# A change to a kernel

A Trainium2 kernel in Tile. Each change is traced through the code before it is run; then its result is given, and at the end why.

## The inputs

From the reference program:

~~~python
kernel_name = 'mk_conv_attn_hybrid_d2_conv_nhwc128_221a8e'
~~~

The reference program's inputs, by name, type and shape:

~~~text
x: float32 [4, 48, 48, 128]
L0_conv_in_proj_w: float32 [512, 128]
L0_conv_conv_w: float32 [256, 1, 3, 3]
L0_conv_conv_b: float32 [256]
L0_conv_x_proj_w: float32 [4, 40, 256]
L0_conv_dt_proj_w: float32 [4, 256, 8]
L0_conv_dt_proj_b: float32 [4, 256]
L0_conv_A_logs: float32 [1024, 16]
L0_conv_Ds: float32 [1024]
L0_conv_norm_g: float32 [256]
L0_conv_norm_b: float32 [256]
L0_conv_out_proj_w: float32 [128, 256]
L1_ffn_sigma: float32 [16]
L1_ffn_phi: float32 [4096, 16]
L1_ffn_M_u: float32 [4, 3, 128, 128]
L1_ffn_M_phi_plus: float32 [4, 16, 128, 128]
L1_ffn_M_phi_minus: float32 [4, 16, 128, 128]
L1_ffn_log_weights: float32 [4]
L1_ffn_gumbel: float32 [4]
~~~

## The kernel

This version passes the check below. Parts that the changes do not touch are left out, as marked.

~~~python
from collections import deque
from contextlib import ExitStack
import concourse.bass as bass
import concourse.tile as tile
from concourse import mybir
from concourse.masks import make_identity
from concourse._compat import with_exitstack
F32 = mybir.dt.float32
AF = mybir.ActivationFunctionType
ALU = mybir.AluOpType
AX = mybir.AxisListType
PSUM = bass.MemoryType.PSUM
DRAM = bass.MemoryType.DRAM
P = 128
B, H, W, C = 4, 48, 48, 128
L = H * W
NJ = L // 256
NT = L // P
D, NS, R, K = 256, 16, 8, 4
NH = D // P
CH = 384
NC = L // CH
NB = CH // P
RW = CH // W
KF = 16
NF = 4
LA = L // 2
SEGS = [(0, 144, 3), (144, 288, 2), (288, 576, 1), (576, 1152, 0)]
# ... lines 29 to 45 stand in the diff
    const = ctx.enter_context(tc.tile_pool(name="const", bufs=1))
    l0 = ctx.enter_context(tc.tile_pool(name="l0", bufs=1))
    st = ctx.enter_context(tc.tile_pool(name="st", bufs=1))
    dram = ctx.enter_context(tc.tile_pool(name="dram", bufs=1, space=DRAM))
    psum = ctx.enter_context(tc.tile_pool(name="psum", bufs=1, space=PSUM))
    nc.scalar.add_instruction(mybir.InstLoadActFuncSet(
        name=nc.get_next_instruction_name(), act_func_set_id=LN_EXP_SET))
    def bank(name):
        return psum.tile([P, 512], F32, tag="as", name=name, bufs=3)
    def scratch(name):
        return psum.tile([P, 512], F32, tag="da", name=name, bufs=3)
    ident = const.tile([P, P], F32, name="ident")
    make_identity(nc, ident)
    mhalf = const.tile([P, NT], F32, name="mhalf")
# ... lines 60 to 62 left out
    def transpose(dst, src, start=True, stop=True):
        n = src.shape[0]
        nc.tensor.matmul(dst, src, ident[:n, :n], is_transpose=True, start=start, stop=stop)
    def load(name, shape, src):
        t = const.tile(shape, F32, name=name)
        nc.sync.dma_start(t, src)
        return t
    win = load("win", [P, 2 * D], a["in_proj_wT"])
    cw = load("cw", [P, NH, 9], a["conv_w"].rearrange("(h p) t -> p h t", p=P))
    cb = load("cb", [P, NH], a["conv_b"].rearrange("(h p) -> p h", p=P))
    xw = load("xw", [P, NH, 2, P], a["x_proj_wT"].rearrange("(h p) q r -> p h q r", p=P))
    dtw = load("dtw", [P, 2, D], a["dt_proj"])
    A = load("A", [P, K, NH, NS], a["A_logs"].rearrange("(k h p) n -> p k h n", p=P, h=NH))
    Dk = load("Dk", [P, K, NH], a["Ds"].rearrange("(k h p) -> p k h", p=P, h=NH))
    ng = load("ng", [P, NH], a["norm_g"].rearrange("(h p) -> p h", p=P))
    nb = load("nb", [P, NH], a["norm_b"].rearrange("(h p) -> p h", p=P))
    ow = load("ow", [P, NH, C], a["out_proj_wT"].rearrange("(h p) c -> p h c", p=P))
    nc.scalar.activation(A, A, AF.Exp)
    nc.vector.tensor_scalar_mul(A, A, -1.0)
    dsum = const.tile([P, NH], F32, name="dsum")
# ... lines 83 to 88 stand in the diff
    nc.vector.memset(gmean, 0.25)
    nc.gpsimd.affine_select(gmean, gmean, pattern=[[-4, C // 4], [0, 4]], compare_op=ALU.is_ge,
                            fill=0.0, base=0, channel_multiplier=1)
    nc.gpsimd.affine_select(gmean, gmean, pattern=[[4, C // 4], [0, 4]], compare_op=ALU.is_ge,
                            fill=0.0, base=3, channel_multiplier=-1)
    gmean = gmean.rearrange("p g c -> p (g c)")
    carry = const.tile([P, NH, NS], F32, name="carry")
    xpad = [const.tile([P, RW + 2, W + 2], F32, name=f"xpad{i}") for i in range(2)]
# ... lines 97 to 103 stand in the diff
        v = t if k % 2 == 0 else t.rearrange("p h w -> p w h")
        return v[:, c * RW:(c + 1) * RW, :]
# ... lines 106 to 111 stand in the diff
    bT = [x[:, :nbt].rearrange("p (c j r n) -> p c j r n", c=NC, j=NB, r=2) for x in spare]
    duTs = [x[:, nbt + i * CH:nbt + (i + 1) * CH] for x in spare for i in range(4)]
    dAs = [st.tile([P, NJ, 2, C], F32, tag="t", name="dAs0").rearrange("p J f c -> p (J f c)"),
           st.tile([P, L + 2], F32, tag="xnT", name="dAs1"), st.tile([P, L], F32, tag="acc", name="dAs2")]
    dAs = [x[:, i * CH:(i + 1) * CH] for x in dAs for i in range(NC)]
    def take(ring):
        ring.append(ring.pop(0))
        return ring[-1]
    def on_pool(b, n, h):
        return (n, h) in (HEAD_C if b == 0 else BODY_C)
    def in_pairs(b, n):
        return n // 2 in PAIRS[b]
    def sigmoid(e, v):
# ... lines 125 to 151 stand in the diff
        nc.vector.tensor_tensor(g[:, 1:2], mv[:, 0:1], g[:, 0:1], ALU.subtract)
        nc.vector.scalar_tensor_tensor(g[:, 2:3], g[:, 1:2], g[:, 1:2], mv[:, 1:2], ALU.mult, ALU.add)
        ps = scratch(f"gv{b}")
# ... lines 155 to 163 stand in the diff
                nc.scalar.mul(dg[:, t], ident, cw[:, 0, t:t + 1])
        for c in range(NC):
# ... lines 166 to 184 stand in the diff
                else:
                    nc.vector.tensor_scalar(as3(v), windows[0], cw[:, h, 0:1], cb[:, h:h + 1], ALU.mult, ALU.add)
                    for t in range(1, 9):
                        nc.vector.scalar_tensor_tensor(as3(v), windows[t], cw[:, h, t:t + 1], as3(v),
                                                       ALU.mult, ALU.add)
                e = l0.tile([P, CH], F32, tag="e", bufs=2, name=f"se{b}_{h}_{c}")
                sigmoid(e, v)
                nc.gpsimd.tensor_tensor(xc[h][:, c * RW:(c + 1) * RW, :], as3(e), as3(v), ALU.mult)
                yield
# ... lines 194 to 197 left out
                for _ in prep(b, 0, 0, firsts[b]):
                    pass
            if b > 0 and c == 2:
                preparing = prep(b, 0, 0, firsts[b])
# ... lines 202 to 212 stand in the diff
                sigmoid(e, v)
                nc.vector.tensor_tensor(e, e, v, ALU.mult)
                nc.sync.dma_start(zs_d[:, h, c * CH:(c + 1) * CH], e)
                yield
    def x_proj(b, q, c):
        cs = slice(c * CH, (c + 1) * CH)
        ps = scratch(f"xp{b}_{q}_{c}")
        for h in range(NH):
            nc.tensor.matmul(ps[:, :CH], xw[:, h, q, :], in_order(begun[b][0][h], q, c),
                             start=(h == 0), stop=(h == NH - 1))
        xd = l0.tile([P, CH], F32, tag="yt", bufs=3, name=f"xd{b}_{q}_{c}")
        nc.scalar.activation(xd, ps[:, :CH], AF.Identity, bias=ones)
        nc.sync.dma_start(xd_d[b][q][:, cs], xd)
        if b == 0:
            ps = scratch(f"bt{b}_{q}_{c}")
# ... lines 228 to 230 left out
    def prep(b, k, c, res):
        q, r0 = k % 2, 64 * (k // 2)
        cs = slice(c * CH, (c + 1) * CH)
        xr = l0.tile([P, CH], F32, tag="xr", bufs=2, name=f"xr{b}_{k}_{c}")[r0:r0 + R + 1]
        nc.sync.dma_start(xr, xd_d[b][q][r0:r0 + R + 1, cs])
        yield
        for h in range(NH):
# ... lines 238 to 247 left out
            nc.vector.scalar_tensor_tensor(w, u, 1.0, e, ALU.subtract, ALU.subtract)
            nc.vector.tensor_tensor(w, r, w, ALU.subtract)
            dt = l0.tile([P, CH], F32, tag=f"dt{h}", bufs=2, name=f"dt{b}_{k}_{c}_{h}")
            nc.scalar.activation(dt, u, AF.Ln)
            nc.gpsimd.tensor_tensor(dt, dt, w, ALU.add)
            du = l0.tile([P, CH], F32, tag=f"du{h}", bufs=2, name=f"du{b}_{k}_{c}_{h}")
            nc.gpsimd.tensor_tensor(as3(du), as3(dt), in_order(begun[b][0][h], k, c), ALU.mult)
            res[h] = dt, du, take(duTs) if b == 0 else None
            yield
        if b == 0:
            yield
            for h in range(NH):
                ps = scratch(f"dut{b}_{k}_{c}_{h}")
                for j in range(NB):
# ... lines 262 to 276 stand in the diff
        for j in range(NB):
            stats = l0.tile([P, NH, 6], F32, tag="est", bufs=2, name=f"est{b}_{c}_{j}")
            for h in range(NH):
                nc.vector.bn_stats(stats[:, h], pl[h][:, j * P:(j + 1) * P])
            nc.vector.bn_aggr(mv[:, j], stats)
        rs = l0.tile([P, NB], F32, tag="ers", bufs=2, name=f"ers{b}_{c}")
        nc.vector.tensor_scalar_add(rs, mv[:, :, 1], 1e-5)
        nc.gpsimd.tensor_tensor(rs, rs, mhalf[:, :NB], ALU.pow)
        yield
        zs = [l0.tile([P, CH], F32, tag="e", bufs=2, name=f"zr{b}_{c}_{h}") for h in range(NH)]
        yg = []
        for h in range(NH):
            nc.sync.dma_start(zs[h], zs_d[:, h, cs])
            for j in range(NB):
                js = slice(j * P, (j + 1) * P)
                nc.vector.tensor_scalar(pl[h][:, js], pl[h][:, js], mv[:, j, 0:1], rs[:, j:j + 1],
                                        ALU.subtract, ALU.mult)
            ps = scratch(f"eb{b}_{c}_{h}")
            for j in range(NB):
                transpose(ps[:, j * P:(j + 1) * P], pl[h][:, j * P:(j + 1) * P])
            g = l0.tile([P, CH], F32, tag="u", bufs=2, name=f"yg{b}_{c}_{h}")
            nc.scalar.activation(g, ps[:, :CH], AF.Identity, scale=ng[:, h:h + 1], bias=nb[:, h:h + 1])
            nc.gpsimd.tensor_tensor(g, g, zs[h], ALU.mult)
            yg.append(g)
            yield
        ps = scratch(f"eo{b}_{c}")
        for j in range(NB):
            for h in range(NH):
                nc.tensor.matmul(ps[:, j * C:(j + 1) * C], yg[h][:, j * P:(j + 1) * P], ow[:, h, :],
                                 start=(h == 0), stop=(h == NH - 1))
        xf = xt.rearrange("p j c -> p (j c)")
        nc.vector.tensor_tensor(xf, xf, ps[:, :NB * C], ALU.add)
        nc.sync.dma_start(t_d[b].rearrange("(j p) c -> p j c", p=P)[:, rows], xt)
        yield
    ORDER = [(k, c) for k in (0, 1, 3, 2) for c in (range(NC) if k < 2 else reversed(range(NC)))]
    def unit(b, k, c, n, h, dt, du, duT, bB, bC, dB):
        name = f"{b}_{k}_{c}_{n}_{h}"
        rev = k >= 2
        first, last = (NC - 1, 0) if rev else (0, NC - 1)
# ... lines 316 to 326 left out
        nc.scalar.activation(dA, dt, AF.Exp, scale=A[:, k, h, n:n + 1])
# ... lines 328 to 342 left out
    def layer0():
        side, ahead = deque(), deque()
        def step(queue):
            while queue:
                try:
                    next(queue[0])
                    return
                except StopIteration:
                    queue.popleft()
        def finish(queue):
            while queue:
                step(queue)
        waiting, ends, side_y = [], [], [None] * NH
        def add_up(keep):
            while len(waiting) > keep:
                s, y, h, start, stop, more = waiting.pop(0)
                for j in range(NB):
                    transpose(y[:, j * P:(j + 1) * P], s[:, j * P:(j + 1) * P], start and j == 0,
# ... lines 361 to 387 stand in the diff
            next(start0)
# ... lines 389 to 403 stand in the diff
                                x_proj(b, 1, j)
                        if n == PREP:
                            preparing = prep(b, *ORDER[i + 1], ready)
                        if n >= PREP and n % 2 == 0:
                            next(preparing, None)
                        if n == NS // 2 and i + 2 == len(ORDER) and 0 < b < B - 1:
                            ahead.append(prologue(b + 1))
                    src = xd_d[b][q].rearrange("(r s n) l -> r s n l", r=2, s=4)[rev, 2:, n, c * CH:(c + 1) * CH]
                    bB = dB = None
                    if b == 0 and n in HEAD_PE:
                        dB = st.tile([P, NB, P], F32, tag="U", bufs=5, name=f"dB{b}_{k}_{c}_{n}")
                        for j in range(NB):
                            nc.scalar.mul(dB[:, j], ident, bT[q][:, c, j, rev, n:n + 1])
# ... lines 417 to 423 stand in the diff
                        pair = in_pairs(b, n)
                        if pair and n % 2 == 0:
                            held[h] = s
                            continue
                        if pair:
                            nc.gpsimd.tensor_tensor(held[h], held[h], s, ALU.add)
# ... lines 430 to 442 stand in the diff
            finish(ahead)
            done[0] = b + 1
            if b == 0:
                for _ in prologue(1):
                    yield 0.002
    def weights():
        sm = lambda n, w: st.tile([P, w], F32, tag=f"w_{n}", name=n)
# ... lines 450 to 454 left out
        nc.vector.tensor_scalar(lg, lg, m[:, 0:1], None, ALU.subtract)
# ... lines 456 to 462 left out
        for i in range(NF):
            nc.vector.tensor_tensor(hard[:, i:i + 1], hard[:, i:i + 1], m[:, 1:2], ALU.mult)
            nc.vector.tensor_tensor(m[:, 1:2], m[:, 1:2], hard[:, i:i + 1], ALU.subtract)
        nc.vector.tensor_sub(wts, hard, lg)
        nc.vector.tensor_add(wts, wts, lg)
        sg, quarter = sm("sg", KF), sm("quarter", KF)
        nc.sync.dma_start(sg, a["sigma"].partition_broadcast(P))
        nc.vector.memset(quarter, 0.25)
        nc.gpsimd.tensor_tensor(sg, sg, quarter, ALU.pow)
        ws = st.tile([P, KF, NF], F32, tag="w_ws", name="ws")
        for i in range(NF):
            nc.vector.tensor_scalar_mul(ws[:, :, i], sg, wts[:, i:i + 1])
# ... lines 475 to 499 stand in the diff
            for i in range(1, NF):
                nc.vector.scalar_tensor_tensor(dst[:, i], src[:, i], w[:, i:i + 1], dst[:, i - 1],
                                               ALU.mult, ALU.add)
        for k in range(KF):
            mp, ms = (st.tile([P, TT], F32, tag="tt", bufs=4, name=f"{x}{k}")[:, :2 * NF * C].rearrange(
# ... lines 505 to 507 left out
            nc.gpsimd.tensor_tensor(ms[:, 0], mp[:, 0], mp[:, 1], ALU.add)
            nc.gpsimd.tensor_tensor(ms[:, 1], mp[:, 0], mp[:, 1], ALU.subtract)
            G = st.tile([P, 2, NF, C], F32, tag="G", bufs=2, name=f"Gw{k}")
            for q in range(2):
                mix(G[:, q], ms[:, q], ws[:, k])
            nc.sync.dma_start(G_d[k], G)
            yield
        for j in range(3):
            mu = st.tile([P, TT], F32, tag="tt", bufs=4, name=f"mu{j}")[:, :NF * C].rearrange("p (i e) -> p i e", i=NF)
            nc.sync.dma_start(mu, a["M_u"][:, j].rearrange("i d e -> d i e"))
            G = st.tile([P, 2, NF, C], F32, tag="G", bufs=2, name=f"Gu{j}")
# ... lines 519 to 522 left out
    GT = 2 * GJ
    def norm_tokens(name, src, dst, g):
        s3, d3 = (t.rearrange("p J f c -> p (J f) c")[:, g * GT:(g + 1) * GT] for t in (src, dst))
        stats = st.tile([P, GT, 6], F32, tag="ln_st", bufs=2, name=f"{name}_st{g}")
# ... lines 527 to 535 left out
    def begin1(b, g):
        if b not in norms:
            norms[b] = (st.tile([P, NJ, 2, C], F32, tag="t", name=f"t{b}"),
                        st.tile([P, NJ, 2, C], F32, tag="xn", bufs=2, name=f"xn{b}"),
                        st.tile([P, L + 2], F32, tag="xnT", name=f"xnT{b}"))
        t, xn, xnT = norms[b]
# ... lines 542 to 553 left out
    def attention(b, t, xn, xnT):
        xn, tf = (x.rearrange("p J f c -> p (J f) c") for x in (xn, t))
        sums = st.tile([P, NT, NC + 1], F32, tag="sums", name=f"sums{b}")
        oT = st.tile([P, L], F32, tag="acc", name=f"oT{b}")
        for c in range(NC):
# ... lines 559 to 561 left out
            for m in range(NT + 1):
# ... lines 563 to 565 left out
                    p = st.tile([P, CH], F32, tag="U", bufs=5, name=f"p{b}_{c}_{m}")
# ... lines 567 to 570 left out
                yield 1.28
            nc.scalar.copy(oT[:, cs], po[:, :CH])
        nc.vector.tensor_reduce(sums[:, :, NC:], sums[:, :, :NC], AX.X, ALU.add)
        nc.vector.reciprocal(sums[:, :, NC], sums[:, :, NC])
        for c in range(NC):
            ps = bank(f"otr{b}_{c}")
            for j in range(NB):
                transpose(ps[:, j * P:(j + 1) * P], oT[:, (c * NB + j) * P:(c * NB + j + 1) * P])
            for j in range(NB):
                m = c * NB + j
                nc.vector.scalar_tensor_tensor(tf[:, m], ps[:, j * P:(j + 1) * P], sums[:, m, NC:], tf[:, m],
                                               ALU.mult, ALU.add)
            yield 0.32
# ... lines 584 to 657 stand in the diff
        uT = st.tile([P, L + 2], F32, tag="xnT", name=f"uT{b}").rearrange("p (f a) -> p f a", f=2)
        nc.vector.memset(uT[:, :, 0:1], 0.0)
        for g in range(NJ // GJ):
            norm_tokens(f"u{b}", t, u, g)
            for J in range(g * GJ, (g + 1) * GJ):
                ps = bank(f"utr{b}_{J}")
                for f in range(2):
                    transpose(ps[:, f * P:(f + 1) * P], u[:, J, f, :])
                nc.scalar.copy(uT[:, :, 1 + J * P:1 + (J + 1) * P], ps[:, :256].rearrange("c (f p) -> c f p", f=2))
            yield 0.64
        acc = st.tile([P, 2, LA], F32, tag="acc", name=f"acc{b}")
        Gu = [st.tile([P, 2, NF, C], F32, tag="G", bufs=2, name=f"Gu{b}_{i}") for i in range(2)]
        nc.sync.dma_start(Gu[0], Gu_d[:, 0:2])
        nc.sync.dma_start(Gu[1][:, 0], Gu_d[:, 2])
        for f in range(2):
            for c in range(LA // CH):
                c0 = c * CH
                ps = bank(f"ar{b}_{f}_{c}")
                for j in range(NB):
                    transpose(ps[:, j * P:(j + 1) * P], t[:, c * NB + j, f, :], start=(j == 0), stop=False)
                for lo, hi, s in segments(c0, c0 + CH):
                    for j in range(3):
                        g, back = (f + j) % 2, (j + 1 - f) // 2
                        nc.tensor.matmul(ps[:, lo - c0:hi - c0], Gu[j // 2][:, j % 2, s, :],
                                         uT[:, g, 1 + lo - back:1 + hi - back], start=False,
# ... lines 683 to 727 stand in the diff
                            yield 10.0
# ... lines 729 to 762 stand in the diff
            while done[0] <= b:
                yield None
            if b not in norms:
                for g in range(NJ // GJ):
                    for _ in begin1(b, g):
                        yield b
            t, xn, xnT = norms[b]
            w = 0.0
            for i, x in enumerate(attention(b, t, xn, xnT)):
# ... lines 772 to 774 left out
                yield b + w / T1
# ... lines 776 to 792 left out
    for _ in second:
        pass
def kernel(**inputs):
# ... lines 796 to 799 left out
    l0, l1 = "L0_conv_", "L1_ffn_"
# ... lines 801 to 809 left out
    phi = np.zeros((KF, 2, LA + P), np.float32)
# ... lines 811 to 841 left out
~~~

## The check

Each version is built for the chip and then run in the instruction-level simulator with its race detector on. The run must end, and the outputs must be finite and agree with the reference within bounds. A version can fail by a data race, a semaphore race, a deadlock, NaN or inf, wrong values, a read of memory that it has not written, or a refusal by the build. The simulator fills memory that was never written with NaN and refuses most reads of bytes that still belong to an earlier tile. Tile gives a tile its slot at its first write; tiles of one tag take their slots in the order in which the code first writes them, while other ready work may be reordered; a deadlock over slots is found when the kernel is built. The race detector takes semaphore waits and drains, with what follows from them, as order. Queue order serves between TensorE's matmuls and transposes, except in the row-tile case below; on another engine it does not order a compute instruction's write after an earlier compute instruction's read, whatever the distance. It also counts as data races, when nothing orders them, two engines on one PSUM bank and 32-partition quadrant, reads included; two matmuls from different row tiles of one tiling mode into one bank and quadrant; and two Pool instructions in which different Q7 cores both read or both write the same 16 partitions, the cores being counted from each operand's start partition. A wait on an engine's compute instruction covers its earlier compute instructions. Most reads of SBUF or PSUM bytes last written under another tensor's name are refused, padding included.

## Change 1, to the kernel above

~~~diff
--- before.py
+++ after.py
@@ -29,17 +29,23 @@
 LN_EXP_SET = 6
 SHIFT = -64.0
 RATE = 0.7
-TT = LA + 1
-SB = 12
+NCB = 5
+NEAR = 2 * CH + 1
+FAR = 2 * NCB * (P + 1)
+TT = FAR + CH + 1
+SB = 10
 HEAD_PE = {n for n in range(NS) if n % 8 not in (0, 3, 6)}
 HEAD_C = {(n, 1) for n in range(NS) if n % 8 != 7}
 BODY_C = set()
 PAIRS = [set(), set(), {0, 2, 4, 6}, {0, 2, 4, 6}]
 FAST = {(3, k) for k in range(0, KF, 2)} | {(2, k) for k in range(10, KF, 2)}
-AHEAD = 3
+AHEAD = 6
 TAPS_PE = 2
+ZSTEP = 16
+YBACK = 10
 PREP = 2
-LAG = 9
+NBC = 5
+LAG = 7
 @with_exitstack
 def hybrid_kernel(ctx: ExitStack, tc: tile.TileContext, a: dict, out: bass.AP):
     nc = tc.nc
@@ -83,6 +89,9 @@
     nc.vector.tensor_add(dsum, Dk[:, 0], Dk[:, 1])
     nc.vector.tensor_add(dsum, dsum, Dk[:, 2])
     nc.vector.tensor_add(dsum, dsum, Dk[:, 3])
+    skip = const.tile([P, NH, P], F32, name="skip")
+    for h in range(NH):
+        nc.vector.tensor_scalar_mul(skip[:, h], ident, dsum[:, h:h + 1])
     ones = const.tile([P, 1], F32, name="ones")
     nc.vector.tensor_add(ones, ident[:, R:R + 1], ident[:, 64 + R:65 + R])
     gmean = const.tile([P, C // 4, 4], F32, name="gmean")
@@ -97,7 +106,8 @@
     for t in xpad:
         nc.vector.memset(t, 0.0)
     t_d = [dram.tile([L, C], F32, name=f"t{b}") for b in range(B)]
-    comb_d = dram.tile([KF * 2, 12, 2 * P], F32, name="comb_d")
+    comb_d = dram.tile([KF * 2, 3 * NCB, 2 * P], F32, name="comb_d")
+    y_d = [dram.tile([L, D], F32, name=f"y{i}_d") for i in range(3)]
     G_d = dram.tile([KF, P, 2, NF, C], F32, name="G_d")
     Gu_d = dram.tile([P, 3, NF, C], F32, name="Gu_d")
     def in_order(t, k, c):
@@ -106,6 +116,7 @@
     def as3(t):
         return t.rearrange("p (r w) -> p r w", w=W)
     begun, firsts, xd_d, done, norms = {}, {}, {}, [0], {}
+    later = deque()
     spare = [st.tile([P, NJ, 2, C], F32, tag="xn", bufs=2, name=f"spare{q}").rearrange("p J f c -> p (J f c)")
              for q in range(2)]
     nbt = NC * NB * 2 * NS
@@ -125,27 +136,33 @@
         nc.scalar.activation(e, v, AF.Exp, scale=-1.0)
         nc.scalar.activation(e, e, AF.Ln, bias=1.0)
         nc.scalar.activation(e, e, AF.Exp, scale=-1.0)
+    def x_columns(b, lo, hi, space, name):
+        n = (hi - lo) * W
+        J = 3 if n == CH else 4
+        xt = l0.tile([P, 4, C], F32, tag="xt", bufs=2, name=f"x{name}{b}_{lo}")[:n // J, :J]
+        nc.sync.dma_start(xt, a["x"][b, lo * W:hi * W].rearrange("(j p) c -> p j c", p=n // J))
+        ps = space(f"xtr{name}{b}_{lo}")
+        for j in range(J):
+            transpose(ps[:, j * n // J:(j + 1) * n // J], xt[:, j])
+        return ps[:, :n]
+    def x_normed(b, g, *rows):
+        ps = x_columns(b, *rows)
+        x = l0.tile([P, (RW + 2) * W], F32, tag="xn", bufs=2, name=f"xn{rows[-1]}{b}_{rows[0]}")[:, :ps.shape[1]]
+        nc.scalar.activation(x, ps, AF.Identity, scale=g[:, 3:4], bias=g[:, 4:5])
+        return x
     def prologue(b):
         zs_d = dram.tile([P, NH, L], F32, tag="zs", bufs=2, name=f"zs{b}")
         xc = [l0.tile([P, H, W], F32, tag=f"xc{h}", name=f"xc{b}_{h}") for h in range(NH)]
         begun[b] = xc, zs_d
         firsts[b] = {}
         xd_d[b] = [dram.tile([P, L], F32, tag=f"xd{q}", bufs=2, name=f"xd{b}_{q}") for q in range(2)]
-        xT = l0.tile([P, L], F32, tag="xT", name=f"xT{b}")
-        src = a["x"][b].rearrange("(j p) c -> p j c", p=P)
         stats = l0.tile([P, NC, 6], F32, tag="gst", name=f"gst{b}")
         for c in range(NC):
-            xt = l0.tile([P, NB, C], F32, tag="xt", bufs=2, name=f"xt{b}_{c}")
-            nc.sync.dma_start(xt, src[:, c * NB:(c + 1) * NB])
-            ps = scratch(f"xtr{b}_{c}")
-            for j in range(NB):
-                transpose(ps[:, j * P:(j + 1) * P], xt[:, j])
-            nc.scalar.copy(xT[:, c * CH:(c + 1) * CH], ps[:, :CH])
-            nc.vector.bn_stats(stats[:, c], xT[:, c * CH:(c + 1) * CH])
+            nc.vector.bn_stats(stats[:, c], x_columns(b, c * RW, (c + 1) * RW, scratch, "s"))
             yield
         mv = l0.tile([P, 2], F32, tag="gmv", name=f"gmv{b}")
         nc.vector.bn_aggr(mv, stats)
-        g = l0.tile([P, 4], F32, tag="gg", name=f"gg{b}")
+        g = l0.tile([P, 5], F32, tag="gg", name=f"gg{b}")
         ps = scratch(f"gm{b}")
         nc.tensor.matmul(ps[:, 0:1], gmean, mv[:, 0:1], start=True, stop=True)
         nc.vector.tensor_copy(g[:, 0:1], ps[:, 0:1])
@@ -155,9 +172,9 @@
         nc.tensor.matmul(ps[:, 0:1], gmean, g[:, 2:3], start=True, stop=True)
         nc.vector.tensor_scalar_add(g[:, 3:4], ps[:, 0:1], 1e-5)
         nc.gpsimd.tensor_tensor(g[:, 3:4], g[:, 3:4], mhalf[:, 0:1], ALU.pow)
-        nc.vector.tensor_scalar(xT, xT, g[:, 0:1], g[:, 3:4], ALU.subtract, ALU.mult)
+        nc.vector.tensor_scalar(g[:, 4:5], g[:, 0:1], g[:, 3:4], -1.0, ALU.mult, ALU.mult)
         yield
-        dg = None
+        dg, space = None, scratch if b else bank
         if b == 0:
             dg = st.tile([P, TT], F32, tag="tt", bufs=4, name="dg")[:, :9 * P].rearrange("p (t c) -> p t c", t=9)
             for t in range(9):
@@ -166,19 +183,21 @@
             for h in range(NH):
                 xp = xpad[h]
                 lo, hi = max(0, c * RW - 1), min(H, (c + 1) * RW + 1)
+                if h == 0:
+                    x = x_normed(b, g, lo, hi, space, "w")
                 if c == 0:
                     nc.vector.memset(xp[:, 0:1, :], 0.0)
                 if c == NC - 1:
                     nc.vector.memset(xp[:, RW + 1:RW + 2, :], 0.0)
-                ps = scratch(f"ip{b}_{h}_{c}")
+                ps = space(f"ip{b}_{h}_{c}")
                 n = (hi - lo) * W
-                nc.tensor.matmul(ps[:, :n], win[:, h * P:(h + 1) * P], xT[:, lo * W:hi * W], start=True, stop=True)
+                nc.tensor.matmul(ps[:, :n], win[:, h * P:(h + 1) * P], x, start=True, stop=True)
                 r = lo - (c * RW - 1)
                 nc.scalar.copy(xp[:, r:r + hi - lo, 1:W + 1], as3(ps[:, :n]))
                 v = l0.tile([P, CH], F32, tag="w", bufs=3, name=f"v{b}_{h}_{c}")
                 windows = [xp[:, t // 3:t // 3 + RW, t % 3:t % 3 + W] for t in range(9)]
                 if dg is not None and h == 0 and c >= TAPS_PE:
-                    ps = scratch(f"cv{b}_{h}_{c}")
+                    ps = space(f"cv{b}_{h}_{c}")
                     for t in range(9):
                         nc.tensor.matmul(ps[:, :CH], dg[:, t], windows[t], start=(t == 0), stop=(t == 8))
                     nc.scalar.activation(v, ps[:, :CH], AF.Identity, bias=cb[:, h:h + 1])
@@ -202,11 +221,13 @@
             if b > 0 and c >= 2:
                 next(preparing, None)
         x_proj(b, 0, NC - 1)
-        for h in range(NH):
-            for c in range(NC):
+        later.append(gate(b, g, zs_d))
+    def gate(b, g, zs_d):
+        for c in range(NC):
+            x = x_normed(b, g, c * RW, (c + 1) * RW, scratch, "z")
+            for h in range(NH):
                 ps = scratch(f"z{b}_{h}_{c}")
-                nc.tensor.matmul(ps[:, :CH], win[:, D + h * P:D + (h + 1) * P], xT[:, c * CH:(c + 1) * CH],
-                                 start=True, stop=True)
+                nc.tensor.matmul(ps[:, :CH], win[:, D + h * P:D + (h + 1) * P], x, start=True, stop=True)
                 v = l0.tile([P, CH], F32, tag="w", bufs=3, name=f"zv{b}_{h}_{c}")
                 nc.scalar.copy(v, ps[:, :CH])
                 e = l0.tile([P, CH], F32, tag="e", bufs=2, name=f"ze{b}_{h}_{c}")
@@ -262,15 +283,23 @@
                     transpose(ps[:, j * P:(j + 1) * P], res[h][1][:, j * P:(j + 1) * P])
                 nc.scalar.copy(res[h][2], ps[:, :CH])
                 yield
-    def epilogue(b, c, y, zs_d):
+    def y_rows(i, c, h):
+        return y_d[i].rearrange("(j p) (h d) -> p h j d", p=P, h=NH)[:, h, c * NB:(c + 1) * NB]
+    def y_back(b, i, c):
+        yr = [l0.tile([P, CH], F32, tag="yr", bufs=4, name=f"yr{b}_{i}_{c}_{h}") for h in range(NH)]
+        for h in range(NH):
+            nc.sync.dma_start(yr[h].rearrange("p (j d) -> p j d", j=NB), y_rows(i, c, h))
+        return yr
+    def epilogue(b, c, y, others, zs_d):
         cs = slice(c * CH, (c + 1) * CH)
         rows = slice(c * NB, (c + 1) * NB)
-        xt = l0.tile([P, NB, C], F32, tag="xt", bufs=2, name=f"xr{b}_{c}")
+        xt = l0.tile([P, 4, C], F32, tag="xt", bufs=2, name=f"xr{b}_{c}")[:, :NB]
         nc.sync.dma_start(xt, a["x"][b].rearrange("(j p) c -> p j c", p=P)[:, rows])
         pl = []
         for h in range(NH):
             yl = l0.tile([P, CH], F32, tag="yt", bufs=3, name=f"yl{b}_{c}_{h}")
-            nc.scalar.copy(yl, y[h][:, :CH])
+            nc.vector.tensor_tensor(yl, y[h][:, :CH], others[0][h], ALU.add)
+            nc.gpsimd.tensor_tensor(yl, yl, others[1][h], ALU.add)
             pl.append(yl)
         yield
         mv = l0.tile([P, NB, 2], F32, tag="emv", bufs=2, name=f"emv{b}_{c}")
@@ -361,27 +390,30 @@
                               stop and j == NB - 1)
                 if start and more is not None:
                     for j in range(NB):
-                        transpose(y[:, j * P:(j + 1) * P], more[:, j * P:(j + 1) * P], False, False)
+                        nc.tensor.matmul(y[:, j * P:(j + 1) * P], more[:, j * P:(j + 1) * P], skip[:, h],
+                                         start=False, stop=False)
                 if stop:
                     ends.pop(0)(h)
-        def end_of(b, k, c, y, ya, xc):
+        def end_of(b, k, c, y, others):
             def end(h):
                 if k == ORDER[-1][0]:
                     side_y[h] = y[h]
                     if h == NH - 1:
-                        side.append(epilogue(b, c, list(side_y), begun[b][1]))
+                        side.append(epilogue(b, c, list(side_y), others, begun[b][1]))
                     return
                 yt = l0.tile([P, CH], F32, tag="yt", bufs=3, name=f"yt{b}_{k}_{c}_{h}")
-                nc.scalar.copy(yt, y[h][:, :CH])
-                ps = scratch(f"yb{b}_{k}_{c}_{h}")
-                for j in range(NB):
-                    transpose(ps[:, j * P:(j + 1) * P], yt[:, j * P:(j + 1) * P])
-                v = in_order(ya[h], k, c)
-                if k == ORDER[0][0]:
-                    nc.vector.scalar_tensor_tensor(v, in_order(xc[h], k, c), dsum[:, h:h + 1], as3(ps[:, :CH]),
-                                                   ALU.mult, ALU.add)
-                else:
-                    nc.vector.tensor_tensor(v, v, as3(ps[:, :CH]), ALU.add)
+                if k < 2:
+                    nc.scalar.copy(yt, y[h][:, :CH])
+                    nc.sync.dma_start(y_rows(k, c, h), yt.rearrange("p (j d) -> p j d", j=NB))
+                    return
+                nc.vector.tensor_tensor(yt, y[h][:, :CH], others[0][h], ALU.add)
+                by_column = y_d[2].rearrange("(r w) (h d) -> w r h d", w=W, h=NH)
+                for i in range(RW):
+                    for j in range(NB):
+                        lo, hi = max(i * H, j * P), min((i + 1) * H, (j + 1) * P)
+                        if lo < hi:
+                            nc.sync.dma_start(by_column[c * RW + i, lo - i * H:hi - i * H, h],
+                                              yt[lo - j * P:hi - j * P, j * P:(j + 1) * P])
             return end
         start0 = prologue(0)
         for _ in range(NC + 1 + AHEAD * NH):
@@ -389,15 +421,17 @@
         ahead.append(start0)
         for b in range(B):
             xc = begun[b][0]
-            ya = [l0.tile([P, H, W], F32, tag=f"ya{h}", name=f"ya{b}_{h}") for h in range(NH)]
             ready = None
             for i, (k, c) in enumerate(ORDER):
                 now, ready, preparing = firsts[b] if i == 0 else ready, {}, None
                 q, rev = k % 2, k // 2
                 y = [psum.tile([P, 512], F32, tag=f"y{h}", name=f"y{b}_{k}_{c}_{h}") for h in range(NH)]
-                ends.extend([end_of(b, k, c, y, ya, xc)] * NH)
+                others = []
+                ends.extend([end_of(b, k, c, y, others)] * NH)
                 held = {}
                 for n in range(NS):
+                    if n == YBACK and k >= 2:
+                        others.extend(y_back(b, x, c) for x in ((1,) if k == 3 else (0, 2)))
                     if i + 1 < len(ORDER):
                         if n == 0 and ORDER[i + 1] == (1, 0):
                             for j in range(NC):
@@ -417,7 +451,7 @@
                     else:
                         bB = l0.tile([P, CH], F32, tag="bB", bufs=3, name=f"bB{b}_{k}_{c}_{n}")
                         nc.sync.dma_start(bB, src[0].partition_broadcast(P))
-                    bC = l0.tile([P, CH], F32, tag="bC", bufs=6, name=f"bC{b}_{k}_{c}_{n}")
+                    bC = l0.tile([P, CH], F32, tag="bC", bufs=NBC, name=f"bC{b}_{k}_{c}_{n}")
                     nc.sync.dma_start(bC, src[1].partition_broadcast(P))
                     for h in range(NH):
                         s = unit(b, k, c, n, h, *now[h], bB, bC, dB)
@@ -430,13 +464,15 @@
                             s = held[h]
                         more = None
                         if k == ORDER[-1][0]:
-                            more = ya[h].rearrange("p h w -> p (h w)")[:, c * CH:(c + 1) * CH]
+                            more = xc[h].rearrange("p h w -> p (h w)")[:, c * CH:(c + 1) * CH]
                         waiting.append((s, y[h], h, n == 0 or (pair and n == 1), n == NS - 1, more))
                         add_up(LAG)
                     step(side)
                     step(ahead)
                     if n % 2 or b == 0:
                         step(ahead)
+                    if n % ZSTEP == ZSTEP - 1:
+                        step(later)
                     yield 1.0 / (NS * len(ORDER))
             add_up(0)
             finish(side)
@@ -475,25 +511,32 @@
         ph = st.tile([P, TT], F32, tag="tt", bufs=4, name="ph")[:2 * KF, :LA]
         nc.sync.dma_start(ph, a["phi"].rearrange("k q l -> (k q) l")[:, :LA])
         lag = lambda m: ph[:, LA - P * (m + 1):LA - P * (m - 1)]
-        both = st.tile([P, TT], F32, tag="tt", bufs=4, name="both")[:2 * KF, :3 * 2 * P].rearrange(
-            "p (j c) -> p j c", j=3)
+        both = st.tile([P, TT], F32, tag="tt", bufs=4, name="both")[:2 * KF, :6 * 2 * P].rearrange(
+            "p (j c) -> p j c", j=6)
         nc.vector.tensor_copy(both[:, 0], lag(3))
         nc.vector.tensor_tensor(both[:, 0, :P], both[:, 0, :P], ph[:, LA - P:], ALU.add)
         for i in (1, 2):
             nc.vector.tensor_tensor(both[:, i], lag(i), lag(3 + i), ALU.add)
+        v, w, m = (both[:, i] for i in range(3, 6))
+        stt = nc.vector.scalar_tensor_tensor
         for i in range(3):
-            comb = st.tile([P, TT], F32, tag="tt", bufs=4, name=f"comb{i}")[:2 * KF, :6 * P].rearrange(
-                "p (j c) -> p j c", j=3)
+            comb = st.tile([P, TT], F32, tag="tt", bufs=4, name=f"comb{i}")[:2 * KF, :NCB * 2 * P].rearrange(
+                "p (j c) -> p j c", j=NCB)
             if i < 2:
-                at = {d: lag(3 * i + 3 + d) for d in range(-2, 3)}
+                d = [lag(3 * i + 1 + x) for x in range(5)]
             else:
-                at = {-2: lag(1), -1: lag(2), 0: both[:, 0], 1: both[:, 1], 2: both[:, 2]}
-            for j, (x, y, z) in enumerate(((2, 1, 0), (0, -1, 1), (-2, -1, 0))):
-                nc.vector.tensor_tensor(comb[:, j], at[x], at[y], ALU.subtract)
-                nc.vector.tensor_tensor(comb[:, j], comb[:, j], at[z], ALU.subtract)
-            nc.sync.dma_start(comb_d[:, 3 * i:3 * i + 3], comb)
-        nc.sync.dma_start(comb_d[:, 9], lag(2))
-        nc.sync.dma_start(comb_d[:, 10:12], both[:, :2])
+                d = [lag(1), lag(2), both[:, 0], both[:, 1], both[:, 2]]
+            nc.vector.tensor_tensor(v, d[1], d[3], ALU.subtract)
+            nc.vector.tensor_tensor(w, d[2], d[3], ALU.subtract)
+            stt(m, v, -0.5, d[0], ALU.mult, ALU.add)
+            nc.vector.tensor_tensor(comb[:, 0], m, d[2], ALU.subtract)
+            stt(comb[:, 1], w, 0.5, d[1], ALU.mult, ALU.add)
+            nc.vector.tensor_scalar_mul(m, v, -1.0 / 3.0)
+            stt(comb[:, 2], w, 0.5, m, ALU.mult, ALU.add)
+            nc.vector.tensor_scalar_mul(comb[:, 3], v, -1.0 / 6.0)
+            stt(m, v, 2.0, d[4], ALU.mult, ALU.add)
+            nc.vector.tensor_tensor(comb[:, 4], m, d[2], ALU.subtract)
+            nc.sync.dma_start(comb_d[:, NCB * i:NCB * (i + 1)], comb)
         yield
         def mix(dst, src, w):
             nc.vector.tensor_scalar_mul(dst[:, 0], src[:, 0], w[:, 0:1])
@@ -584,74 +627,77 @@
     def segments(lo, hi):
         return [(max(lo, x), min(hi, y), s) for x, y, s in SEGS if x < hi and y > lo]
     def taps(t, lo, hi):
-        return t[:, LA - 1 - lo:(LA - 1 - hi if hi < LA else None):-1]
-    def conv(ps, u, tt, g, back, c0):
-        nb_ = (c0 + CH) // P
-        for J in range(nb_):
+        return t[:, TT - 2 - lo:TT - 2 - hi:-1] if hi < TT - 1 else t[:, TT - 2 - lo::-1]
+    def comb(t, i, back):
+        i *= P + 1
+        return t[:, i + 127 + back:(i + back - 1 if i + back else None):-1]
+    def near(ps, u, t, g, back, J0, c, start, stop):
+        c0, last = c * CH, (c + 1) * NB - 1
+        for J in range(J0, last + 1):
             lo = max(c0, J * P)
-            nc.tensor.matmul(ps[:, lo - c0:CH], u[:, J, g, :], taps(tt, lo - J * P - back, c0 + CH - J * P - back),
-                             start=(J == 0), stop=(J == nb_ - 1))
-    cts, xs, sums_at = [], [], []
+            nc.tensor.matmul(ps[:, lo - c0:CH], u[:, J, g, :], taps(t, lo - J * P - back, c0 + CH - J * P - back),
+                             start=start and J == J0, stop=stop and J == last)
+    def ends(ps, u0, u2, t, i, back, start, stop):
+        nc.tensor.matmul(ps[:, :P], u2, comb(t, i, back), start=start, stop=False)
+        nc.tensor.matmul(ps[:, 2 * P:CH], u0, comb(t, i + 4, back), start=False, stop=stop)
+    def middles(ps, us, t, i, back, start, stop):
+        for x in range(3):
+            nc.tensor.matmul(ps[:, x * P:(x + 1) * P], us[:, x], comb(t, i + 1 + x, back),
+                             start=start and x == 0, stop=stop and x == 2)
+    def u_sums(dst, u0, u1, u2):
+        nc.vector.tensor_tensor(dst[2], u0, u2, ALU.add)
+        nc.vector.tensor_tensor(dst[0], dst[2], u1, ALU.add)
+        nc.vector.tensor_tensor(dst[1], dst[2], u1, ALU.subtract)
+        nc.vector.scalar_tensor_tensor(dst[2], u1, 2.0, u2, ALU.mult, ALU.add)
+        nc.vector.scalar_tensor_tensor(dst[2], u0, 4.0, dst[2], ALU.mult, ALU.add)
+    ctx_tiles, vs_tiles = [], []
     def fast_tiles(b, u):
-        if not cts:
+        if not ctx_tiles:
             ring = [l0.tile([P, H, W], F32, tag=x, name=f"ring_{x}").rearrange("p h w -> p (h w)")
-                    for x in ("xc0", "xc1", "ya0", "ya1")]
-            ring.append(l0.tile([P, L], F32, tag="xT", name="ring_xT"))
-            cts.extend(x[:, :12 * (P + 1)].rearrange("p (i c) -> p i c", i=12) for x in ring[:4])
-            xs.extend(x[:, 12 * (P + 1):12 * (P + 1) + 512] for x in ring)
-            sums_at.append(ring[4])
-        us = sums_at[0][:, :2 * 2 * 3 * C].rearrange("p (x g i c) -> p x g i c", x=2, g=2, i=3)
-        pairs = ((1, 2), (0, 2), (0, 1))
-        for x in range(2):
-            for i, (p, q) in enumerate(pairs):
-                nc.vector.tensor_tensor(us[:, x, :, i], u[:, x * NB + p], u[:, x * NB + q], ALU.add)
-        vs = [[l0.tile([P, NB, C], F32, tag="bC", bufs=6, name=f"vs{b}_{x}_{g}") for g in range(2)] for x in range(2)]
+                    for x in ("xc0", "xc1")]
+            n = NCB * (P + 1)
+            ctx_tiles.extend(x[:, i * n:(i + 1) * n] for i in range(2) for x in ring)
+            vs_tiles.extend(x[:, 2 * n:2 * n + 6 * C].rearrange("p (i c) -> p i c", i=6) for x in ring)
         for g in range(2):
-            nc.vector.tensor_tensor(vs[0][g], u[:, :NB, g], u[:, NB:2 * NB, g], ALU.add)
-            for i, (p, q) in enumerate(pairs):
-                nc.vector.tensor_tensor(vs[1][g][:, i], vs[0][g][:, p], vs[0][g][:, q], ALU.add)
-        return us, vs
-    def conv_fast(name, u, sums, tt, ct, g, back):
-        us, vs = sums
-        back_ = lambda i: ct[:, i, 127 + back:(back - 1 if back else None):-1]
-        def below(ps, c, stop):
-            for i in range(NB):
-                nc.tensor.matmul(ps[:, i * P:CH], u[:, c * NB + i, g, :], taps(tt, -back, CH - i * P - back),
-                                 start=(i == 0), stop=stop and i == NB - 1)
-        def full(part, ps, new, blocks, sums, combs, single):
-            for i in range(3):
-                nc.tensor.matmul(ps[:, (2 - i) * P:(3 - i) * P], blocks[:, i], back_(combs + i),
-                                 start=new and i == 0, stop=i == 2)
+            v = vs_tiles[g]
+            nc.vector.tensor_tensor(v[:, :NB], u[:, :NB, g], u[:, NB:2 * NB, g], ALU.add)
+            u_sums([v[:, 3 + i] for i in range(3)], *(v[:, i] for i in range(3)))
+        return vs_tiles
+    def conv_fast(name, u, us, vs, tt, ctx, g, back):
+        def full(part, y, ps, whole, u0, u2, us, t, i):
+            ends(ps, u0, u2, t, i, back, not whole, True)
             px = scratch(f"c{part}x{name}")
-            for at, i, d in ((0, 0, -1), (2, 1, 0), (1, 2, 1)):
-                nc.tensor.matmul(px[:, at * P:(at + 1) * P], sums[:, i], single(d), start=(at == 0), stop=(at == 1))
-            x = take(xs)
-            nc.scalar.copy(x[:, P:P + CH], px[:, :CH])
-            nc.scalar.copy(x[:, :P], px[:, 2 * P:CH])
-            return x
-        def of_lag(mid):
-            return lambda d: taps(tt, (mid + d) * P - back, (mid + d + 1) * P - back)
-        y = [l0.tile([P, CH], F32, tag="s", bufs=SB, name=f"U{name}_{c}") for c in range(3)]
-        ps = bank(f"cb{name}")
-        x = full("b", ps, True, u[:, NB:2 * NB, g], us[:, 1, g], 0, of_lag(3))
+            middles(px, us, t, i, back, True, True)
+            m = l0.tile([P, CH], F32, tag="yr", bufs=4, name=f"m{part}{name}")
+            nc.scalar.copy(m, px[:, :CH])
+            m1, m2, m3 = (m[:, x * P:(x + 1) * P] for x in range(3))
+            y0, y1, y2 = (y[:, x * P:(x + 1) * P] for x in range(3))
+            pq = l0.tile([P, CH], F32, tag="yt", bufs=3, name=f"pq{part}{name}")
+            p, q = pq[:, :P], pq[:, P:2 * P]
+            nc.gpsimd.tensor_tensor(p, m1, m2, ALU.add)
+            nc.gpsimd.tensor_tensor(q, m1, m2, ALU.subtract)
+            nc.gpsimd.tensor_tensor(y0, p, m3, ALU.add)
+            nc.vector.scalar_tensor_tensor(y1, m3, 2.0, q, ALU.mult, ALU.add)
+            nc.vector.scalar_tensor_tensor(y2, m3, 4.0, p, ALU.mult, ALU.add)
+            if whole:
+                nc.vector.tensor_tensor(y, y, ps[:, :CH], ALU.add)
+            else:
+                y, ps = (v[:, :CH].rearrange("p (i c) -> p i c", i=3)[:, ::2] for v in (y, ps))
+                nc.vector.tensor_tensor(y, y, ps, ALU.add)
+        y = [l0.tile([P, CH], F32, tag="bC", bufs=NBC, name=f"U{name}_0")]
+        y += [l0.tile([P, CH], F32, tag="s", bufs=SB, name=f"U{name}_{c}") for c in (1, 2)]
         m = l0.tile([P, CH], F32, tag="bB", bufs=3, name=f"cm{name}")
-        nc.vector.tensor_tensor(m, ps[:, :CH], x[:, P:P + CH], ALU.add)
-        nc.gpsimd.tensor_tensor(m, m, x[:, :CH], ALU.add)
+        full("b", m, bank(f"cb{name}"), False, u[:, NB, g], u[:, 2 * NB - 1, g], us[1][g], tt, 0)
         ps = bank(f"cz{name}")
-        below(ps, 2, False)
-        x = full("z", ps, False, u[:, :NB, g], us[:, 0, g], 3, of_lag(6))
-        nc.vector.tensor_tensor(y[2], ps[:, :CH], x[:, P:P + CH], ALU.add)
-        nc.gpsimd.tensor_tensor(y[2], y[2], x[:, :CH], ALU.add)
+        near(ps, u, tt, g, back, 2 * NB, 2, True, False)
+        full("z", y[2], ps, True, u[:, 0, g], u[:, NB - 1, g], us[0][g], tt, NCB)
         nc.gpsimd.tensor_tensor(y[2], y[2], m, ALU.add)
         yield y
         ps = bank(f"ca{name}")
-        below(ps, 0, True)
+        near(ps, u, tt, g, back, 0, 0, True, True)
         nc.scalar.copy(y[0], ps[:, :CH])
-        ps = bank(f"cx{name}")
-        x = full("x", ps, True, vs[0][g], vs[1][g], 6, lambda d: back_(10 + d))
-        nc.vector.tensor_tensor(y[1], ps[:, :CH], x[:, P:P + CH], ALU.add)
-        nc.gpsimd.tensor_tensor(y[1], y[1], x[:, :CH], ALU.add)
-        nc.vector.tensor_tensor(y[1], y[1], m, ALU.subtract)
+        full("x", y[1], bank(f"cx{name}"), False, vs[g][:, 0], vs[g][:, 2], vs[g][:, 3:], ctx, 0)
+        nc.gpsimd.tensor_tensor(y[1], y[1], m, ALU.subtract)
         nc.vector.tensor_tensor(y[1], y[1], y[0], ALU.subtract)
     def stu(b, t):
         u = st.tile([P, NJ, 2, C], F32, tag="xn", bufs=2, name=f"u{b}")
@@ -683,45 +729,58 @@
                                          stop=(j == 2 and hi == c0 + CH))
                 nc.vector.tensor_copy(acc[:, f, c0:c0 + CH], ps[:, :CH])
                 yield 2.24
-        phi = a["phi"]
+        us = st.tile([P, 2, 2, 3, C], F32, tag="us", name=f"us{b}")
+        for x in range(2):
+            u_sums([us[:, x, :, i] for i in range(3)], *(u[:, x * NB + i] for i in range(3)))
+        us = [[us[:, x, g] for g in range(2)] for x in range(2)]
+        reg = st.tile([P, 2, CH], F32, tag="reg", name=f"reg{b}")
         late = []
-        sums = None
-        def load_filter(k):
+        def load_filter(k, columns):
             G = st.tile([P, 2, NF, C], F32, tag="G", bufs=2, name=f"G{b}_{k}")
             nc.sync.dma_start(G, G_d[k])
-            tt = [st.tile([P, TT], F32, tag="tt", bufs=4, name=f"tt{b}_{k}_{q}") for q in range(2)]
+            t = [st.tile([P, TT], F32, tag="tt", bufs=4, name=f"tt{b}_{k}_{q}") for q in range(2)]
             for q in range(2):
-                row = phi[k, q]
-                nc.sync.dma_start(tt[q], bass.AP(row.tensor, row.offset, [[1, P], [1, LA + 1]]))
-            return G, tt
+                row = a["phi"][k, q]
+                nc.sync.dma_start(t[q][:, TT - columns:],
+                                  bass.AP(row.tensor, row.offset + LA + 1 - columns, [[1, P], [1, columns]]))
+            return G, t
+        def load_combs(dst, k, q, i, n):
+            row = comb_d[2 * k + q, i]
+            nc.sync.dma_start(dst.rearrange("p (i c) -> p i c", i=n),
+                              bass.AP(row.tensor, row.offset, [[1, P], [2 * P, n], [1, P + 1]]))
         def project(name, f, c, terms):
-            c0 = c * CH
             ps = bank(f"pr{name}")
+            c0 = min(c, 2) * CH
             for lo, hi, s in segments(c0, c0 + CH):
                 for i, (G, U) in enumerate(terms):
                     nc.tensor.matmul(ps[:, lo - c0:hi - c0], G[:, s, :], U[:, lo - c0:hi - c0],
                                      start=(i == 0), stop=(i == len(terms) - 1))
-            o = acc[:, f, c0:c0 + CH]
-            nc.vector.tensor_tensor(o, o, ps[:, :CH], ALU.add)
+            o = acc[:, f, c0:c0 + CH] if c < 3 else reg[:, f]
+            if c == 3 and not in_reg[f]:
+                nc.vector.tensor_copy(o, ps[:, :CH])
+                in_reg[f] = True
+            else:
+                nc.vector.tensor_tensor(o, o, ps[:, :CH], ALU.add)
         def even_odd(f, q):
             return (f + q) % 2, 1 if (q == 1 and f == 0) else 0
         def finish():
             while late:
                 project(*late.pop(0))
+        vs, in_reg = None, [False, False]
         for k0 in range(0, KF, 2):
             if (b, k0) in FAST:
-                if sums is None:
-                    sums = fast_tiles(b, u)
+                if vs is None:
+                    vs = fast_tiles(b, u)
                 for k in (k0, k0 + 1):
-                    G, tt = load_filter(k)
-                    ct = [take(cts) for q in range(2)]
+                    G, t = load_filter(k, CH + 1)
+                    ctx = [take(ctx_tiles) for q in range(2)]
                     for q in range(2):
-                        row = comb_d[2 * k + q]
-                        nc.sync.dma_start(ct[q], bass.AP(row.tensor, row.offset, [[1, P], [2 * P, 12], [1, P + 1]]))
+                        load_combs(t[q][:, :FAR], k, q, 0, 2 * NCB)
+                        load_combs(ctx[q], k, q, 2 * NCB, NCB)
                     for f in range(2):
                         U = []
                         for q in range(2):
-                            for y in conv_fast(f"{b}_{k}_{f}_{q}", u, sums, tt[q], ct[q], *even_odd(f, q)):
+                            for y in conv_fast(f"{b}_{k}_{f}_{q}", u, us, vs, t[q], ctx[q], *even_odd(f, q)):
                                 yield 10.0
                                 finish()
                             U.append(y)
@@ -729,34 +788,54 @@
                         for c in range(LA // CH):
                             late.append((f"{b}_{k}_{f}_{c}", f, c, [(G[:, q], U[q][c]) for q in range(2)]))
                 continue
-            loaded = [load_filter(k) for k in (k0, k0 + 1)]
+            loaded = [load_filter(k, NEAR) for k in (k0, k0 + 1)]
+            for c, f in [(c, f) for c in range(2) for f in range(2)] + [(c, f) for f in range(2) for c in (2, 3)]:
+                if (c, f) == (2, 0):
+                    for k, (_, t) in zip((k0, k0 + 1), loaded):
+                        for q in range(2):
+                            load_combs(t[q][:, :FAR], k, q, 0, 2 * NCB)
+                terms = []
+                for k, (G, t) in zip((k0, k0 + 1), loaded):
+                    for q in range(2):
+                        g, back = even_odd(f, q)
+                        name = f"{b}_{k}_{f}_{q}_{c}"
+                        ps = bank(f"cv{name}")
+                        if c < 2:
+                            near(ps, u, t[q], g, back, 0, c, True, True)
+                        elif c == 2:
+                            near(ps, u, t[q], g, back, 2 * NB, 2, True, False)
+                            for x in range(2):
+                                ends(ps, u[:, x * NB, g], u[:, x * NB + 2, g], t[q], NCB * (1 - x), back, False, x == 1)
+                        else:
+                            for x in range(2):
+                                middles(ps, us[x][g], t[q], NCB * (1 - x), back, x == 0, x == 1)
+                        U = st.tile([P, CH], F32, tag="U", bufs=5, name=f"U{name}")
+                        nc.scalar.copy(U, ps[:, :CH])
+                        terms.append((G[:, q], U))
+                        finish()
+                        yield (1.28, 3.2, 2.2, 1.3)[c]
+                late.append((f"{b}_{k0}_{f}_{c}", f, c, terms))
+                yield 2.56
+        finish()
+        if in_reg[0]:
             for f in range(2):
-                for c in range(LA // CH):
-                    terms = []
-                    for k, (G, tt) in zip((k0, k0 + 1), loaded):
-                        for q in range(2):
-                            g, back = even_odd(f, q)
-                            name = f"{b}_{k}_{f}_{q}_{c}"
-                            ps = bank(f"cv{name}")
-                            U = st.tile([P, CH], F32, tag="U", bufs=5, name=f"U{name}")
-                            conv(ps, u, tt[q], g, back, c * CH)
-                            nc.scalar.copy(U, ps[:, :CH])
-                            terms.append((G[:, q], U))
-                            finish()
-                            yield (3 * c + 2) * 0.64
-                    late.append((f"{b}_{k0}_{f}_{c}", f, c, terms))
-                    yield 2.56
-        finish()
+                y = acc[:, f, 2 * CH:].rearrange("p (i c) -> p i c", i=3)
+                m1, m2, m3 = (reg[:, f, x * P:(x + 1) * P] for x in range(3))
+                nc.vector.tensor_tensor(y, y, m1.unsqueeze(1).to_broadcast([P, 3, P]), ALU.add)
+                nc.vector.tensor_tensor(y[:, ::2], y[:, ::2], m2.unsqueeze(1).to_broadcast([P, 2, P]), ALU.add)
+                nc.vector.tensor_tensor(y[:, 1], y[:, 1], m2, ALU.subtract)
+                for i, w in enumerate((1.0, 2.0, 4.0)):
+                    nc.vector.scalar_tensor_tensor(y[:, i], m3, w, y[:, i], ALU.mult, ALU.add)
         dst = out[b].rearrange("(J p f) c -> p J f c", p=P, f=2)
         for J in range(NJ):
             ps = bank(f"ot{b}_{J}")
             for f in range(2):
                 transpose(ps[:, f * P:(f + 1) * P], acc[:, f, J * P:(J + 1) * P])
-            o = st.tile([P, 2, C], F32, tag="o", bufs=2, name=f"o{b}_{J}")
-            nc.vector.tensor_copy(o.rearrange("p f c -> p (f c)"), ps[:, :256])
-            nc.sync.dma_start(dst[:, J], o)
+            o = st.tile([P, CH], F32, tag="U", bufs=5, name=f"o{b}_{J}")[:, :2 * C]
+            nc.vector.tensor_copy(o, ps[:, :2 * C])
+            nc.sync.dma_start(dst[:, J], o.rearrange("p (f c) -> p f c", f=2))
             yield 0.22
-    T1 = 889.0
+    T1 = 828.0
     def layer1():
         setup = weights()
         for b in range(B):
~~~

### Trace

1. Hunks in order.
- Constants: `NCB=5`, `NEAR=769`, `FAR=1290`, `TT=1675` (was 1153), `SB=10`, `AHEAD=6`, `LAG=7`, `NBC=5`, `YBACK=10`, `ZSTEP=16`.
- `skip` [P,2,128] in const; `comb_d` has 15 rows; three DRAM tiles `y_d`; deque `later`.
- `x_columns`, `x_normed`: tag "xt" is [P,4,C], new l0 tag "xn" [P,480] x2; `xT` removed; `g` has 5 columns; `space` is `bank` for b=0.
- The z loop moves to generator `gate`, queued on `later`.
- `y_rows`, `y_back` (tag "yr", 4 slots); `epilogue` and `end_of` go through DRAM; `ya` removed; `more` is `xc` times `skip`.
- `weights` builds five combs per group.
- `taps`, `comb`, `near`, `ends`, `middles`, `u_sums`, `conv_fast` rewritten; `us`, `reg` added; tag "o" replaced by "U".

2. `x_columns`. Statistics: n=384, J=3, 128 partitions. `bn_stats` on VectorE reads one PSUM input, which is legal. Windows: c=0 has rows 0..9, n=432, J=4, 108 partitions; middle chunks n=480, 120 partitions; c=5 has rows 39..48, n=432. `j * n // J` parses as (j*n)//J = 108j, and `ident[:108,:108]` fits. `x_normed` gives x*rs + g4 with g4 = mean*rs*(-1), the old normalisation. Scale and bias are SBUF pointers.

3. Does `gate` finish before `epilogue` reads `zs_d`? `gate` has 6*2=12 yields. `step(later)` runs at n=15, once per (k,c), 24 times per batch. For b>0 `later.append` happens when the prologue ends, before batch b's loop, so steps i=0..11 write all 12 pieces. For b=0, `start0` is advanced 6+1+12=19 times, which consumes all conv yields; `step(ahead)` at n=0 ends it and appends before n=15. The first epilogue is traced after i=18. The stale exhausted generator is popped by `step` in the same call. For b+1 the gate is appended near i=22/23 of batch b and writes the other `zs` tile. Coverage is complete.

4. `g` (tag "gg", one slot) now lives until gate step 11 of batch b; prologue(b+1) first writes it at i≥22 or after the loop. `x` in `gate` is held across one chunk in "xn" (2 slots); a prologue `x` beside it takes the second. Case b=1,2: prologue(b+1) is appended at i=22, n=8, with 1 or 2 steps per n: 8 n give 12 steps, i=23 gives 24; it needs 19, so it ends during i=23 and no prologue window competes afterwards. Its `xc` writes wait for the last `xc` readers, see step 6.

5. DRAM order. `LAG=7`: the stop entry of chunk i, h=1 is popped when 7 later entries follow, by n=3 of the next chunk without pairs. With pairs {0,2,4,6}, n=0,1,4,5 give 2 entries per pair and n=2,3,6,7 give 2 each: 2,4,6,8 after n=1,2,3,5, so popped by n=5, before `YBACK=10`. Read of `y_d[1]` chunk 5 at i=12 (k=3,c=5), n=10 follows the write from i=11. Read of `y_d[2]` at i=18, n=10 follows the last write from i=17; all columns are in. `others` is filled at n=10, before `end` runs in the next chunk. `by_column`: token i*48+r of chunk c maps to column 8c+i, row r; partition and block follow `lo - j*P`. Correct, with DMA at odd start partitions allowed.

6. `xc` as `more`. For k=2 `add_up` traces matmuls reading `xc[h]` of batch b, with `start` entries popped LAG later. For i=23 these come at about n=3..5. Prologue(b+1), appended at i=22, n=8, yields 6 times for statistics (steps at n=8:1, 9:2, 10:1, 11:2), once more at n=12, and writes `xc` of b+1 (tag "xc0", one slot) at n=13 of i=22. That write needs the old `xc` released. The old kernel also read old `xc`? Its last reader is `prep(b, ORDER[23])`, started at n=2, stepping at even n: load at n=2, h=0 at n=4, h=1 at n=6, all before n=8. That explains the condition `i + 2 == len(ORDER)` at `n == NS // 2`. In the old code `more` was `ya`, so `xc` was free by then. Now the readers of old `xc` include the `more` matmuls of i=23, traced at i=23, n≈3..5, after the new tile's first write in trace order.

7. Is that a cycle, or can the new write wait? The Pool write `xc[0]` of b+1 waits for release, holding `e` ("e", 2 slots) and `v` ("w", 3 slots) of prologue piece (c=0,h=0). Piece (0,1) takes the second "e" and also blocks, on "xc1". Later first writes of tag "e" then cannot proceed. Those include the epilogue's `zs` tiles ("e"): the epilogue of chunk i=22 is traced in i=23 and would wait. Release needs the `more` matmuls of i=23 into `y` of i=23 (tags y0,y1, one slot), which need `y` of i=22 released, by epilogue stage 1 of i=22: `yl` ("yt", 3 slots) and `others`. `yl` of i=22 needs two "yt" slots; `pl` of epilogue i=21 is freed by its later stages.

8. Timing of epilogue i=21 (b=1, no pairs): end h=1 pops at n=3 of i=22; `step(side)` runs stage 1 at n=3, stats n=4, h=0 n=5, h=1 n=6, output n=7. All precede n=13, so its "e" and "yt" tiles are free. Epilogue i=22 stage 1 needs two `yl`, written h=0 then h=1. Other "yt" users traced between: `xd` in `x_proj(b+1,0,·)` inside the prologue (lines 194-197 are left out; `x_proj(b, 0, NC - 1)` is printed). The `xd` first write depends on a matmul reading new `xc`.

9. Order within "yt". Prologue steps: n=13 gives pieces 1,2; n=14 piece 3; n=15 pieces 4,5; i=23 n=0 piece 6, n=1 pieces 7,8, n=2 piece 9, n=3: `step(side)` precedes. So chunks c=0..3 are traced before `yl` of i=22. Printed lines start `prep(b,0,0)` at c==2, which reads `xd_d[b][0]` chunk 0, so `x_proj(b+1,0,0)` is traced by c=2, at i=22, n=15. Its `xd` precedes `yl` of i=22 in tag "yt", and tiles of one tag are first written in code order. Cycle: `yl`(22) after `xd`(b+1), which waits on new `xc`, which waits on `more` matmuls of i=23, which wait on the y slot, which waits on `yl`(22). Tag "da" gives the same: the x_proj scratch blocks later scratch tiles.

10. Does an unchanged line move the prologue? The printed context keeps `if n == NS // 2 and i + 2 == len(ORDER) and 0 < b < B - 1: ahead.append(prologue(b + 1))`, and the stepping rates are unchanged. `later` does not delay it. The cycle stands for b=1 and b=2. For b=0 the prologue follows the loop and is safe.

11. Remaining places. `taps`: column TT-2-lo=1673-lo; loaded columns start at 906 (NEAR) or 1290 (fast); `near` c=1 reaches hi=768, lowest column 906; back=1 gives column 1674. Combs overwrite [0,1290) after the c<2 reads; c=2 needs columns ≥1290. `ends` opens with `start` on the first matmul only; `full` with whole=False reads blocks 0 and 2 only. Ring use 1290+768=2058 ≤ 2304. Space: l0 loses 27 KiB for ya and xT, st gains 8.2+6+3 KiB; the total cannot be formed.

12. Weighing. The data paths close. The new read of `xc` in the last chunk lands after the next batch's `xc` is first written in a one-slot tag, and the in-order "yt" tag closes a cycle. A slot deadlock is found at build, ahead of any run-time fault. The exact place of `x_proj` in the prologue is partly unseen, but the printed `prep` at c==2 bounds it. Forecast: deadlock.

Verdict before the run: it deadlocks (chance of passing: 12 in 100).

### Result

The version deadlocked.

~~~text
DeadlockException: Deadlock detected!
Tile yr1_0_0_0_27193 (needed by I-27195, InstDMACopy from kernel.py::291) is waiting for a slot of tag 'yr' of pool 'l0' (bufs=4); all of that tag's slots are held by yr1_0_1_0_26252, yr1_0_1_1_26253, yr1_2_1_0_26256, yr1_2_1_1_26257.
Tile xw2_31_26778 (needed by I-26779, InstDMACopy from kernel.py::143) is waiting for a slot of tag 'xt' of pool 'l0' (bufs=2); all of that tag's slots are held by xw2_15_26556, xw2_23_26679.
Tile xc2_0_26176 (needed by I-26437, InstTensorTensor from kernel.py::211) is waiting for a slot of tag 'xc0' of pool 'l0' (bufs=1); all of that tag's slots are held by xc1_0_12654.
Tile xc2_1_26177 (needed by I-26456, InstTensorTensor from kernel.py::211) is waiting for a slot of tag 'xc1' of pool 'l0' (bufs=1); all of that tag's slots are held by xc1_1_12655.
Tile bC1_2_0_5_27008 (needed by I-27009, InstDMACopy from kernel.py::455) is waiting for a slot of tag 'bC' of pool 'l0' (bufs=5); all of that tag's slots are held by bC1_2_0_0_26602, bC1_2_0_1_26657, bC1_2_0_2_26741, bC1_2_0_3_26816, bC1_2_0_4_26918.
Tile s1_2_0_5_0_27011 (needed by I-27012, InstTensorTensor from kernel.py::355) is waiting for a slot of tag 's' of pool 'l0' (bufs=10); all of that tag's slots are held by s1_2_0_0_0_26605, s1_2_0_0_1_26614, s1_2_0_1_0_26660, s1_2_0_1_1_26669, s1_2_0_2_0_26744, s1_2_0_2_1_26753, s1_2_0_3_0_26819, s1_2_0_3_1_26828, s1_2_0_4_0_26921, s1_2_0_4_1_26933.
Tile bB1_2_0_8_27129 (needed by I-27130, InstDMACopy from kernel.py::453) is waiting for a slot of tag 'bB' of pool 'l0' (bufs=3); all of that tag's slots are held by bB1_2_0_5_27006, bB1_2_0_6_27053, bB1_2_0_7_27092.
Tile se2_0_1_26503 (needed by I-26504, InstActivation from kernel.py::136) is waiting for a slot of tag 'e' of pool 'l0' (bufs=2); all of that tag's slots are held by se2_0_0_26433, se2_1_0_26452.
[cut]
~~~

## Trying a fix

Steps 6 to 9 found this: `xc2_0` and `xc2_1` wait for `xc1_0` and `xc1_1`, `se2_0_1` and `xw2_31` queue behind them, and `yr1_0_0_0` waits for readers in the blocked epilogue. The next prologue must write `xc` after the last chunk's `more` matmuls.

~~~diff
--- before.py
+++ after.py
@@ -441,6 +441,6 @@
                         if n >= PREP and n % 2 == 0:
                             next(preparing, None)
-                        if n == NS // 2 and i + 2 == len(ORDER) and 0 < b < B - 1:
-                            ahead.append(prologue(b + 1))
+                    if n == NS // 4 and i + 1 == len(ORDER) and 0 < b < B - 1:
+                        ahead.append(prologue(b + 1))
                     src = xd_d[b][q].rearrange("(r s n) l -> r s n l", r=2, s=4)[rev, 2:, n, c * CH:(c + 1) * CH]
                     bB = dB = None
~~~

The prologue starts at n=4 of i=23, and its eighth step, the first to write `xc`, comes at n=9. The last `more` matmul is traced at n=4 for b=1 and n=6 for b=2, and the epilogue of i=22 starts by n=5, so the cycle opens. `finish(ahead)` completes the prologue before the next batch. A hidden risk is `fast_tiles`, which reuses `xc`, `yr` and `bC`; its timing against layer 0 rests on left-out lines, as does the space total. Chance of passing: 70 in 100.

The patched version passed the check.

The run confirms that starting the prologue later opens the cycle, and the forecast's counts of n=9, n=4 and n=6 hold. It does not show which shared tag closed the cycle; the patched version was not run on a chip. Of the tags named as a hidden risk, `fast_tiles` itself takes only `xc0` and `xc1`; `yr` and `bC` are taken in `conv_fast`. The patch cures the fault for the check and keeps the rest of the change. It gives up the overlap of the next prologue with the second half of i=22 and the first quarter of i=23.

## Why change 1 failed

The deciding rules come from the check: a tile gets its slot at its first write, and tiles of one tag are first written in the order of the code. A write of the next batch's `xc` that stands ahead of the old tile's last reader may wait for it, but the build deadlocks when the work that leads to that reader must queue, in a shared tag, behind a tile that waits on the new `xc`. Before the change `more` read `ya`, and the last reader of the old `xc` was `prep` for i=23, done by n=6 of i=22, so the prologue appended at n=8 found the slot free.

On a chip. The build stops while the instructions are being ordered, so no program exists and nothing reaches a chip.

The trace in hindsight. The forecast was right. Step 6 decided it, and step 9 closed the cycle with a link that stays likely.

Step 3, "steps i=0..11 write all 12 pieces": in the failing version, for b=2 and 3, the first piece is traced at i=23, n=15 of the batch before, and the rest at i=0..10. In the patched version the prologue ends in `finish(ahead)`, and the count of the step fits again. Step 6, "about n=3..5": n=3 and 4 for b=1, n=5 and 6 for b=2.

Steps 9 and 12 rested on left-out lines for the place of `x_proj`. Step 9, "at i=22, n=15": the printed `if b > 0 and c == 2` stands after the loop over `h`, so it bounds `x_proj(2, 0, 0)` only to i=23, n=1, which is still before `yl` at n=3. The b=2 cycle of step 10 was not seen in a run of its own; the patch moves that prologue too. No second fault showed: the patched version passed.

To carry over. When a change adds a later reader to a tile, compare that reader's place in the code with the first write of the tile that takes its slot, above all where the next batch's prologue is interleaved. If the write comes first, follow the tags that its dependents share with the work that frees the old tile.
